# A change to a kernel

A Trainium2 kernel in raw Bass. Each change is traced through the code before it is run; then its result is given, and at the end why.

## The inputs

From the reference program:

~~~python
kernel_name = 'mk_audio_tower_d2_tok_audfeat512_r4_27d2d0'
~~~

The reference program's inputs, by name, type and shape:

~~~text
x: float32 [64, 375, 2]
L0_tok_W: float32 [256, 128]
L0_tok_b: float32 [128]
L0_tok_gamma: float32 [128]
L0_tok_beta: float32 [128]
L0_attn_proxy: float32 [16, 128]
L0_ffn_W_q: float32 [128, 1024]
L0_ffn_keys: float32 [8, 64, 2, 64]
L0_ffn_down_embed: float32 [16384, 128]
L0_ffn_up_embed: float32 [16384, 128]
L1_attn_We1: float32 [512, 128]
L1_attn_be1: float32 [512]
L1_attn_We2: float32 [128, 512]
L1_attn_be2: float32 [128]
L1_attn_Wk1: float32 [512, 128]
L1_attn_bk1: float32 [512]
L1_attn_Wk2: float32 [256, 512]
L1_attn_bk2: float32 [256]
L1_ffn_gate_w: float32 [128, 8]
L1_ffn_gate_b: float32 [8]
L1_ffn_w1: float32 [8, 128, 256]
L1_ffn_b1: float32 [8, 256]
L1_ffn_w2: float32 [8, 256, 128]
L1_ffn_b2: float32 [8, 128]
~~~

## The kernel

This version passes the check below. Parts that the changes do not touch are left out, as marked.

~~~python
from contextlib import ExitStack
import concourse.bass as bass
from concourse import mybir
F32 = mybir.dt.float32
ALU = mybir.AluOpType
ACT = mybir.ActivationFunctionType
AX = mybir.AxisListType
D = 128
CLIPS, PATCHES = 64, 4
BLOCK = 128
TILES = CLIPS * PATCHES // 128
PROXIES = 16
HEADS, KEYS, DKEY, TOPK = 8, 64, 64, 16
GROUPS, GHEADS = 2, 4
SCORED = ((0, 1), (1, 2), (2, 4), (4, 6), (6, 8))
WEIGHED = ((0, 4), (4, 6), (6, 8))
HIDDEN = 512
CH = HIDDEN // 128
EXPERTS, FCH = 8, 2
BIASES_AT = (5, 2)
NORMS = 5
TOK_EPS, LN_EPS = 1e-3, 1e-5
REMOVED = -3.4028234663852886e38
TAKEN = 3.0e38
RECTS = [(i, max(i, 1), TOPK // (i + 1)) for i in (0, 1, 2, 4, 8)]
PAIRS = sum(ni * nj for _, ni, nj in RECTS)
# ... lines 27 to 29 left out
ROWS = dict(up=D, b2=D)
# ... lines 31 to 37 left out
def build(nc, patches_in, tok_w_in, tok_b_in, const_in, later_in, rows_in, keyw_in, mlpw_in, w1_in, w2_in, out):
    with ExitStack() as ctx:
        def sb(name, shape):
            return ctx.enter_context(nc.sbuf_tensor(name, shape, F32))
        def bank(name):
            return ctx.enter_context(nc.psum_tensor(name, [128, 512], F32))
        def sem(name):
            return ctx.enter_context(nc.semaphore(name))
# ... lines 46 to 49 left out
        RC, n_rows = columns(ROWS)
# ... lines 51 to 54 left out
        const = sb("const", [128, n_const])
        later = sb("later", [128, n_later])
        rows = sb("rows", [PAIRS, n_rows])
# ... lines 58 to 61 left out
        ident, gamma, beta = const[:, CC["ident"]], const[:, CC["gamma"]], const[:, CC["beta"]]
        causal, proxy_t = const[:, CC["causal"]], const[:, CC["proxy"]]
        beta_col = const[:, CC["beta_col"]]
        other_clip = later[:, LC["clip"]]
# ... lines 66 to 68 left out
        wk2_t = mlpw[:, MC["wk2"]].rearrange("h (c d) -> h c d", c=CH)
        ones = sb("ones", [128, 128])
        eps = sb("eps", [128, 2])
        proxy_c = sb("proxy_c", [128, PROXIES])
        keymat = sb("keymat", [128, HEADS, 2, KEYS])
        stats = sb("stats", [128, TILES, NORMS, 6])
        mv = sb("mv", [128, TILES, NORMS, 2])
# ... lines 76 to 85 left out
        kappa = sb("kappa", [128, TILES])
        h = sb("h", [128, TILES, 4, D])
        h_bias = sb("h_bias", [128, TILES, D])
        xn = sb("xn", [128, TILES, 2, D])
        xt = sb("xt", [128, TILES, 2, 128])
        negmax = sb("negmax", [128, TILES, 3])
        total = sb("total", [128, TILES, 3])
        inv = sb("inv", [128, TILES, 3])
# ... lines 94 to 97 left out
        scores = sb("scores", [128, TILES, HEADS, 2, KEYS])
        rest = sb("rest", [128, TILES, HEADS, 2, KEYS])
        best = sb("best", [128, TILES, HEADS, 2, TOPK])
        pairs = sb("pairs", [128, TILES, HEADS, PAIRS])
        shifted = sb("shifted", [128, TILES, HEADS, PAIRS])
        expo = sb("expo", [128, TILES, HEADS, PAIRS])
# ... lines 104 to 114 stand in the diff
        gelu_t = sb("gelu_t", [PAIRS, TILES, 128])
        expert_t = sb("expert_t", [PAIRS, TILES, 128])
        hk = sb("hk", [128, TILES, CH, 128])
        he = sb("he", [128, TILES, CH, 128])
        kq = sb("kq", [128, TILES, 2, 128])
        embs = sb("embs", [128, TILES, D])
        logits = sb("logits", [128, TILES, 128])
        clip_p = sb("clip_p", [128, TILES, 128])
        clip_t = sb("clip_t", [128, TILES, 128])
# ... lines 124 to 134 left out
        chain = [bank(f"chain{t}") for t in range(TILES)]
        wide = [bank(f"wide{i}") for i in range(6)]
        patches_s = [sem(f"patches_in{t}") for t in range(TILES)]
        keyw_s = [sem(f"keyw_in{b}") for b in range(2)]
        tok_w_s, tok_b_s, const_s, later_s, rows_s, mlpw_s, w1_s, w2_s, stored = (
            sem(n) for n in ("tok_w_in", "tok_b_in", "const_in", "later_in", "rows_in", "mlpw_in",
                             "w1_in", "w2_in", "stored"))
        consts_set, busy_set, bias_rows_set = sem("consts_set"), sem("busy_set"), sem("bias_rows_set")
        proxy_mean_done, proxy_c_ready = sem("proxy_mean_done"), sem("proxy_c_ready")
        keymat_done, keymat_ready = sem("keymat_done"), sem("keymat_ready")
        stats_ready, var_ready, lnvar_ready, rstd_ready, h_ready, xn_ready, xt_done, xt_ready = (
            each(n) for n in ("stats_ready", "var_ready", "lnvar_ready", "rstd_ready", "h_ready",
                              "xn_ready", "xt_done", "xt_ready"))
        proj_done, scaled_ready, rstd_diag_ready, h0_t_done, h0_t_ready, h0_centred_ready, rstd_sq_ready = (
            sem(n) for n in ("proj_done", "scaled_ready", "rstd_diag_ready", "h0_t_done", "h0_t_ready",
                             "h0_centred_ready", "rstd_sq_ready"))
        (prods_done, prods_t_done, prod_max, prods_ready, prods_t_ready, mix_ready, mix_sum, mix_inv,
         mix_t_done, mix_t_ready, att_done, att_ready, att_out, total_diag_ready, z_done, z_ready,
         kappa_ready) = (sem(n) for n in (
            "prods_done", "prods_t_done", "prod_max", "prods_ready", "prods_t_ready", "mix_ready", "mix_sum",
            "mix_inv", "mix_t_done", "mix_t_ready", "att_done", "att_ready", "att_out", "total_diag_ready",
# ... lines 156 to 168 stand in the diff
        (key_done, query_done, embs_done, key_ready,
         query_ready, embs_ready, logits_done, logits_ready, logit_max, clip_ready, clip_inv,
         clip_t_done, clip_t_ready, clip_out) = (sem(n) for n in (
            "key_done", "query_done", "embs_done",
            "key_ready", "query_ready", "embs_ready", "logits_done", "logits_ready", "logit_max",
            "clip_ready", "clip_inv", "clip_t_done", "clip_t_ready", "clip_out"))
        (gate_done, gate_ready, gate_sorted, gate_two, gate_neg_ready, gate_left_ready,
         gate_exp_ready, gate_w_ready, gate_sum, gate_inv, gate_t_done, gate_t_ready, b2_done,
         hid_done, hid_ready, expert_done, gate_raw_ready, b2_ready) = (sem(n) for n in (
# ... lines 178 to 182 left out
        h_bias_ready = sem("h_bias_ready")
        score_bank = [(wide[0], wide[1], wide[4], wide[5], wide[2]),
                      (wide[3], wide[0], wide[1], wide[5], wide[2])]
        fold_bank = [wide[2], wide[3]]
        down_bank = wide[4]
        prods_bank = (wide[4], wide[5])
# ... lines 189 to 194 stand in the diff
        block = ctx.enter_context(nc.Block())
        @block.sync
# ... lines 197 to 203 stand in the diff
            sp.dma_start(rows[:, :], rows_in).then_inc(rows_s, 16)
            sp.dma_start(mlpw[:, :], mlpw_in).then_inc(mlpw_s, 16)
            sp.dma_start(w1[:, :, :, :], w1_in).then_inc(w1_s, 16)
            sp.dma_start(w2[:, :, :, :], w2_in).then_inc(w2_s, 16)
            for t in range(TILES):
                sp.wait_ge(acc_ready[t], EXPERTS)
                sp.dma_start(out[t * 128:(t + 1) * 128, :], acc[:, t, EXPERTS, :]).then_inc(stored, 16)
            sp.wait_ge(stored, 16 * TILES)
        @block.gpsimd
        def _(pool):
            pool.memset(ones[:, :], 1.0).then_inc(consts_set, 1)
            pool.memset(eps[:, 0:1], TOK_EPS).then_inc(consts_set, 1)
            pool.memset(eps[:, 1:2], LN_EPS).then_inc(consts_set, 1)
            for t in range(TILES):
                pool.memset(gate[:, t, EXPERTS:16], REMOVED).then_inc(consts_set, 1)
            def build_pairs(t, g):
                hs = slice(g * GHEADS, (g + 1) * GHEADS)
                pool.wait_ge(best16, 2 * HEADS * t + 2 * GHEADS * (g + 1))
                at = 0
                for i0, ni, nj in RECTS:
                    shape = [128, GHEADS, ni, nj]
                    pool.tensor_tensor(
                        pairs[:, t, hs, at:at + ni * nj].rearrange("p h (i j) -> p h i j", j=nj),
                        best[:, t, hs, 0, i0:i0 + ni].unsqueeze(3).to_broadcast(shape),
                        best[:, t, hs, 1, 0:nj].unsqueeze(2).to_broadcast(shape),
# ... lines 229 to 238 stand in the diff
                    ALU.subtract).then_inc(shifted_ready, 1)
            def take_pairs(t):
                h0, h1 = WEIGHED[0]
                hs = slice(h0, h1)
# ... lines 243 to 263 stand in the diff
                pool.wait_ge(h_ready[t], 3)
                pool.tensor_tensor(h_bias[:, t, :], h[:, t, 2, :], later[:, LC["be2"]],
                                   ALU.add).then_inc(h_bias_ready, 1)
            def centre_h0(t):
                pool.wait_ge(h_ready[t], 1)
                pool.wait_ge(var_ready[t], 2)
                pool.tensor_tensor(h0_centred[:, t, :], h[:, t, 0, :],
                                   mv[:, t, 1, 0:1].to_broadcast([128, D]), ALU.subtract)\
                    .then_inc(h0_centred_ready, 1)
            def spread_total(t):
                if t == 0:
                    pool.wait_ge(const_s, 16)
                pool.wait_ge(mix_sum, t + 1)
                pool.tensor_tensor(total_diag[:, t, :], ident, total[:, t, 0:1].to_broadcast([128, 128]),
                                   ALU.mult).then_inc(total_diag_ready, 1)
            centre_h0(0)
            spread_total(0)
            centre_h0(1)
# ... lines 282 to 298 stand in the diff
            def stay_warm(n, bank=wide[5]):
                for _ in range(n):
                    nc.tensor.matmul(bank[:, 0:256], busy[:, 0:128], busy[:, :],
                                     start=True, stop=True)
            def token_bias(t):
# ... lines 304 to 306 left out
                nc.tensor.matmul(chain[t][:, 0:D], ones[:, :], bias_rows[:, :], start=True, stop=False)
            def project(t):
# ... lines 309 to 311 left out
                for c in range(2):
                    last = nc.tensor.matmul(chain[t][:, 0:D], patches[:, t, c, :],
                                            tok_w[:, c, :], start=False, stop=(c == 1))
                last.then_inc(proj_done, 1)
            def proxy_mean():
                pe.wait_ge(const_s, 16)
# ... lines 318 to 368 left out
            def key_scores(t, q):
                h0, h1 = SCORED[q]
# ... lines 371 to 374 left out
                if t == 0:
                    pe.wait_ge(keymat_ready, (h1 - 1) // GHEADS + 1)
# ... lines 377 to 383 left out
            def down(t):
                if t == 0:
                    pe.wait_ge(later_s, 16)
                    pe.wait_ge(scores_ready, 3)
                pe.wait_ge(z_ready, t + 1)
                nc.tensor.matmul(down_bank[:, t * 64:t * 64 + PAIRS], z_t[:, t, :], later[:, LC["down"]],
                                 start=True, stop=True).then_inc(down_done, 1)
            def turn_gelu(t):
                pe.wait_ge(gelu_ready, TILES)
                nc.tensor.transpose(down_bank[0:PAIRS, 128 + t * 128:256 + t * 128], gelu[:, t, :], ident)\
                    .then_inc(gelu_t_done, 1)
            def sum_heads(t, n):
                h0, h1 = WEIGHED[n]
# ... lines 397 to 411 stand in the diff
                    pe.wait_ge(mlpw_s, 16)
                else:
                    pe.wait_ge(hid_ready, 3)
                units = ((0, 1), (2, 3), (0, 1, 2, 3))[i]
                for c, u in enumerate(units):
                    last = nc.tensor.matmul(mlp_bank[t][i][:, c * 128:(c + 1) * 128],
# ... lines 418 to 435 stand in the diff
                for c in range(c0, c1):
                    last = nc.tensor.matmul(mlp_bank[t][2][:, 0:D], he[:, t, c, :], we2_t[:, c, :],
# ... lines 438 to 448 stand in the diff
                    .then_inc(clip_t_done, 1)
# ... lines 450 to 457 stand in the diff
                                 start=True, stop=True).then_inc(gate_done, 1)
            def expert_hidden(t, e):
# ... lines 460 to 464 left out
                for f in range(FCH):
                    last = nc.tensor.matmul(hid_bank[n % len(hid_bank)][:, f * 128:(f + 1) * 128],
                                            w1[:, e, f, :], xt[:, t, 1, :], start=True, stop=True)
                last.then_inc(hid_done, 1)
# ... lines 469 to 474 stand in the diff
                if before:
                    pe.wait_ge(acc_ready[before[-1][0]], before[-1][1] + 1)
# ... lines 477 to 479 left out
                for f in range(FCH):
                    last = nc.tensor.matmul(to[:, 0:D], hid[:, t, e, f, :],
                                            w2[:, e, f, :], start=(f == 0), stop=(f == FCH - 1))
                last.then_inc(expert_done, 1)
# ... lines 484 to 534 left out
            turn_gelu(0)
            turn_gelu(1)
# ... lines 537 to 557 stand in the diff
            expert_up(1)
            expert_hidden(0, 1)
# ... lines 560 to 563 left out
            turn_x(1, 2)
            expert_output(0, 2)
# ... lines 566 to 573 stand in the diff
            turn_gate(0)
            values(1, 0, 4)
# ... lines 576 to 605 left out
        @block.scalar
        def _(act):
# ... lines 608 to 619 stand in the diff
                                     scale=-0.5).then_inc(rstd_ready[t], 1)
            def spread_rstd(t):
                if t == 0:
                    act.wait_ge(const_s, 16)
                act.wait_ge(rstd_ready[t], 1)
                nc.scalar.activation(rstd_diag[:, t, :], ident, ACT.Copy, scale=rstd[:, t, 0:1])\
                    .then_inc(rstd_diag_ready, 1)
            def keep_h0_t(t):
                act.wait_ge(h0_t_done, t + 1)
                nc.scalar.activation(h0_t[:, t, :], chain[t][:, 128:256], ACT.Identity, bias=beta_col)\
                    .then_inc(h0_t_ready, 1)
            def square_rstd(t):
                act.wait_ge(lnvar_ready[t], 2)
                nc.scalar.activation(rstd_sq[:, t:t + 1], lnvar[:, t, 1:2], ACT.Exp, scale=-1.0)\
                    .then_inc(rstd_sq_ready, 1)
            def keep_z_t(t):
                act.wait_ge(z_done, t + 1)
                nc.scalar.activation(z_t[:, t, :], z_bank[t][:, 256:384], ACT.Copy).then_inc(z_ready, 1)
# ... lines 638 to 651 left out
            def keep_keymat(b):
                act.wait_ge(keymat_done, GHEADS * (b + 1))
                nc.scalar.activation(
                    keymat[:, b * GHEADS:(b + 1) * GHEADS, :, :].rearrange("f h a k -> f (h a k)"),
                    fold_bank[b][:, :], ACT.Copy).then_inc(keymat_ready, 1)
            def keep_scores(t, q):
                h0, h1 = SCORED[q]
                act.wait_ge(scores_done, len(SCORED) * t + q + 1)
                nc.scalar.activation(
                    scores[:, t, h0:h1, :, :].rearrange("p h a k -> p (h a k)"),
                    score_bank[t][q][:, 0:(h1 - h0) * 2 * KEYS], ACT.Copy).then_inc(scores_ready, 1)
            def expert_gelus():
                act.wait_ge(down_done, TILES)
                act.wait_ge(kappa_ready, TILES)
                for t in range(TILES):
                    nc.scalar.activation(gelu[:, t, :], down_bank[:, t * 64:t * 64 + PAIRS], ACT.Gelu,
                                         scale=kappa[:, t:t + 1]).then_inc(gelu_ready, 1)
                nc.scalar.preload_act_table_set("natural_log_exp_and_others")
            def keep_gelu_t():
                act.wait_ge(gelu_t_done, TILES)
# ... lines 672 to 688 stand in the diff
                for c, u in enumerate(((0, 1), (2, 3), (0, 1, 2, 3))[i]):
                    nc.scalar.activation(to[:, t, u, :], mlp_bank[t][i][:, c * 128:(c + 1) * 128],
                                         ACT.Relu, bias=bias[:, u:u + 1]).then_inc(mlp_ready[i], 1)
            def keep_keys(t):
                act.wait_ge(key_done, t + 1)
                nc.scalar.activation(kq[:, t, 0, :], mlp_bank[t][0][:, 0:128], ACT.Identity,
# ... lines 695 to 701 stand in the diff
                nc.scalar.activation(embs[:, t, :], mlp_bank[t][2][:, 0:D], ACT.Copy)\
# ... lines 703 to 709 stand in the diff
                act.wait_ge(clip_t_done, t + 1)
                nc.scalar.activation(clip_t[:, t, :], chain[t][:, 128:256], ACT.Copy)\
                    .then_inc(clip_t_ready, 1)
            def gate_softmax(t):
                act.wait_ge(gate_neg_ready, t + 1)
                nc.scalar.activation(gate_exp[:, t, :], gate[:, t, 0:EXPERTS], ACT.Exp,
                                     bias=gate_neg[:, t:t + 1]).then_inc(gate_exp_ready, 1)
            def keep_gate_t(t):
                act.wait_ge(gate_t_done, t + 1)
                nc.scalar.activation(gate_t[:, t, :], chain[t][0:EXPERTS, 0:128], ACT.Copy)\
                    .then_inc(gate_t_ready, 1)
            def expert_relu(t, e):
                n = EXPERTS * t + e
                act.wait_ge(hid_done, n + 1)
                for f in range(FCH):
                    unit = e * FCH + f
                    last = nc.scalar.activation(
                        hid[:, t, e, f, :], hid_bank[n % len(hid_bank)][:, f * 128:(f + 1) * 128],
                        ACT.Relu, bias=b1[:, unit:unit + 1])
                last.then_inc(hid_ready, 1)
# ... lines 730 to 765 left out
            keep_scores(1, 3)
            keep_scores(1, 4)
# ... lines 768 to 804 stand in the diff
            expert_relu(0, 1)
            log_var(1, 3)
# ... lines 807 to 810 left out
            mlp_relu(1, 0)
            mlp_relu(1, 2)
# ... lines 813 to 835 left out
        @block.vector
        def _(dve):
# ... lines 838 to 851 stand in the diff
                dve.wait_ge(proj_done, t + 1)
                nc.vector.bn_stats(stats[:, t, 0, :], chain[t][:, 0:D]).then_inc(stats_ready[t], 1)
            def token_centre(t):
                if t == 0:
                    dve.wait_ge(const_s, 16)
                dve.wait_ge(var_ready[t], 1)
                nc.vector.scalar_tensor_tensor(scaled[:, t, :], chain[t][:, 0:D], mv[:, t, 0, 0:1],
                                               gamma, ALU.subtract, ALU.mult)\
                    .then_inc(scaled_ready, 1)
            def token_out(t):
                dve.wait_ge(scaled_ready, t + 1)
                dve.wait_ge(rstd_ready[t], 1)
                nc.vector.scalar_tensor_tensor(h[:, t, 0, :], scaled[:, t, :], rstd[:, t, 0:1],
                                               beta, ALU.mult, ALU.add).then_inc(h_ready[t], 1)
            def centre_proxy():
                dve.wait_ge(proxy_mean_done, 1)
                nc.vector.scalar_tensor_tensor(proxy_c[:, :], proxy_bank[:, 0:PROXIES], -1.0 / D, proxy_t,
                                               ALU.mult, ALU.add).then_inc(proxy_c_ready, 1)
            def proxy_max(t):
                dve.wait_ge(prods_done, t + 1)
                nc.vector.tensor_reduce(negmax[:, t, 0:1], chain[t][:, 256:256 + PROXIES],
                                        axis=AX.X, op=ALU.max, negate=True).then_inc(prod_max, 1)
# ... lines 874 to 912 left out
            def last_keys(t, hd):
                for a in range(2):
                    dve.wait_ge(rest_ready, 2 * HEADS * t + 2 * hd + a + 1)
                    nc.vector.max(best[:, t, hd, a, 8:16], rest[:, t, hd, a, :]).then_inc(best16, 1)
            def first_pairs(t, h0):
                dve.wait_ge(pairs_ready, len(RECTS) * (GROUPS * t + h0 // GHEADS + 1))
                for hd in (h0, h0 + 1):
                    nc.vector.max(pair_top[:, t, hd, 0:8], pairs[:, t, hd, :]).then_inc(pair8, 1)
            def strike_pairs(t, h0):
                for hd in (h0, h0 + 1):
                    dve.wait_ge(pair8, HEADS * t + hd + 1)
                    nc.vector.match_replace(left8[:, t, hd, :], pair_top[:, t, hd, 0:8],
                                            pairs[:, t, hd, :], REMOVED).then_inc(left8_ready, 1)
            def last_pairs(t, h0):
                for hd in (h0, h0 + 1):
                    dve.wait_ge(left8_ready, HEADS * t + hd + 1)
                    nc.vector.max(pair_top[:, t, hd, 8:16], left8[:, t, hd, :]).then_inc(pair16, 1)
            def drop_pairs(t, h0):
                for hd in (h0, h0 + 1):
                    dve.wait_ge(pair16, HEADS * t + hd + 1)
                    nc.vector.match_replace(left16[:, t, hd, :], pair_top[:, t, hd, 8:16],
                                            left8[:, t, hd, :], REMOVED).then_inc(left16_ready, 1)
            def pair_weights(t, n):
# ... lines 936 to 957 stand in the diff
                    dve.wait_ge(gelu_t_ready, 1)
                nc.vector.tensor_tensor(expert_t[:, t, :], chain[t][0:PAIRS, 0:128], gelu_t[:, t, :],
                                        ALU.mult).then_inc(expert_t_ready, 1)
            def add_experts(t):
# ... lines 962 to 971 stand in the diff
                dve.wait_ge(logits_done, t + 1)
# ... lines 973 to 980 stand in the diff
                nc.vector.reciprocal(inv[:, t, 1:2], total[:, t, 1:2]).then_inc(clip_inv, 1)
            def add_clip(t):
                dve.wait_ge(clip_out, t + 1)
                dve.wait_ge(clip_inv, t + 1)
                dve.wait_ge(h_bias_ready, t + 1)
                nc.vector.scalar_tensor_tensor(h[:, t, 3, :], chain[t][:, 256:384], inv[:, t, 1:2],
                                               h_bias[:, t, :], ALU.mult, ALU.add)\
                    .then_inc(h_ready[t], 1)
            def gate_copy(t):
                dve.wait_ge(gate_done, t + 1)
                nc.vector.tensor_tensor(gate[:, t, 0:EXPERTS], chain[t][:, 0:EXPERTS],
# ... lines 992 to 996 left out
            def gate_strike(t):
                dve.wait_ge(gate_sorted, t + 1)
                nc.vector.tensor_scalar(gate_neg[:, t:t + 1], gate_top[:, t, 0:1], -1.0, None,
                                        ALU.mult).then_inc(gate_neg_ready, 1)
# ... lines 1001 to 1107 left out
            first_pairs(0, 4)
            strike_pairs(0, 4)
            last_pairs(0, 4)
# ... lines 1111 to 1126 stand in the diff
            last_keys(1, 1)
            expert_mix(0)
# ... lines 1129 to 1135 stand in the diff
            variance(0, 3)
# ... lines 1137 to 1142 stand in the diff
            strike_keys(1, 5)
            last_keys(1, 5)
            first_keys(1, 6)
# ... lines 1146 to 1154 left out
            first_pairs(1, 2)
            strike_pairs(1, 2)
            last_pairs(1, 2)
# ... lines 1158 to 1182 stand in the diff
            gate_strike(0)
            add_experts(1)
# ... lines 1185 to 1188 left out
            gate_total(0)
            gate_inverse(0)
            gate_scale(0)
# ... lines 1192 to 1198 stand in the diff
            add_expert(0, 3)
            clip_inverse(1)
            add_clip(1)
# ... lines 1202 to 1226 left out
def kernel(**inputs):
# ... lines 1228 to 1243 left out
    keys = np.zeros((2, DKEY, HEADS, 2, KEYS), np.float32)
# ... lines 1245 to 1288 left out
~~~

## The check

Each version is built for the chip and then run in the instruction-level simulator with its race detector on. The run must end, and the outputs must be finite and agree with the reference within bounds. A version can fail by a data race, a semaphore race, a deadlock, NaN or inf, wrong values, a read of memory that it has not written, or a refusal by the build. The simulator fills memory that was never written with NaN and refuses most reads of bytes that still belong to an earlier tile.

## Change 1, to the kernel above

~~~diff
--- before.py
+++ after.py
@@ -104,11 +104,16 @@
         left8 = sb("left8", [128, TILES, HEADS, PAIRS])
         left16 = sb("left16", [128, TILES, HEADS, PAIRS])
         pair_top = sb("pair_top", [128, TILES, HEADS, TOPK])
-        chosen = sb("chosen", [128, TILES, HEADS, PAIRS])
         norm16 = sb("norm16", [128, TILES, HEADS])
         inv16 = sb("inv16", [128, TILES, HEADS])
         taken = sb("taken", [128, TILES, WEIGHED[0][1], PAIRS])
-        negbest = sb("negbest", [128, TILES, HEADS])
+        top_shift = sb("top_shift", [128, TILES, HEADS, TOPK])
+        weight = sb("weight", [128, TILES, HEADS, PAIRS])
+        joined = sb("joined", [128, 2, PAIRS])
+        paired = sb("paired", [128, 2, PAIRS])
+        halves = sb("halves", [128, PAIRS])
+        clip_diag = sb("clip_diag", [128, 128])
+        clip_eps = sb("clip_eps", [128, 1])
         top_exp = sb("top_exp", [128, TILES, HEADS, TOPK])
         share = sb("share", [128, TILES, HEADS, PAIRS])
         gelu = sb("gelu", [128, TILES, PAIRS])
@@ -156,13 +161,15 @@
             "z_done", "z_ready", "kappa_ready"))
         gelu_t_done, gelu_t_ready = sem("gelu_t_done"), sem("gelu_t_ready")
         (scores_done, down_done, scores_ready, gelu_ready, best8, rest_ready, best16, pairs_ready,
-         shifted_ready, expo_ready, pair8, left8_ready, pair16, left16_ready, taken_ready, negbest_ready,
+         shifted_ready, expo_ready, pair8, left8_ready, pair16, left16_ready, taken_ready, top_shift_ready, top_exp_ready,
          norm16_ready, inv16_ready, expert_w_done, expert_t_ready, up_done) = (sem(n) for n in (
             "scores_done", "down_done", "scores_ready", "gelu_ready", "best8", "rest_ready",
             "best16", "pairs_ready", "shifted_ready", "expo_ready", "pair8", "left8_ready",
-            "pair16", "left16_ready", "taken_ready", "negbest_ready", "norm16_ready", "inv16_ready",
+            "pair16", "left16_ready", "taken_ready", "top_shift_ready", "top_exp_ready", "norm16_ready", "inv16_ready",
             "expert_w_done", "expert_t_ready", "up_done"))
-        chosen_ready = [sem(f"chosen_ready{n}") for n in range(len(WEIGHED))]
+        weight_ready = [sem(f"weight_ready{n}") for n in range(len(WEIGHED))]
+        joined_ready, paired_ready, halves_ready, clip_diag_ready, clip_eps_ready, query_half = (sem(n) for n in (
+            "joined_ready", "paired_ready", "halves_ready", "clip_diag_ready", "clip_eps_ready", "query_half"))
         share_ready = [sem(f"share_ready{n}") for n in range(len(WEIGHED))]
         mlp_done = [sem(f"mlp_done{i}") for i in range(3)]
         mlp_ready = [sem(f"mlp_ready{i}") for i in range(3)]
@@ -189,6 +196,9 @@
         proxy_bank = wide[1]
         z_bank = (wide[0], wide[3])
         mlp_bank = [(wide[4], chain[t], wide[5]) for t in range(TILES)]
+        query_bank = (wide[1], chain[1])
+        residual_bank = wide[3]
+        logit_bank = wide[2]
         hid_bank = (wide[0], wide[1], wide[4])
         expert_bank = [(wide[2], wide[3]) * 3 + (wide[5], wide[2]),
                        (wide[3], wide[5], wide[2], chain[0]) * 2]
@@ -197,7 +207,6 @@
         def _(sp):
             sp.dma_start(tok_w[:, :, :], tok_w_in).then_inc(tok_w_s, 16)
             sp.dma_start(patches[:, 1, :, :], patches_in[1, :, :, :]).then_inc(patches_s[1], 16)
-            sp.dma_start(const[:, :], const_in).then_inc(const_s, 16)
             for b in range(2):
                 sp.dma_start(keyw[:, b, :, :], keyw_in[b, :, :, :]).then_inc(keyw_s[b], 16)
             sp.dma_start(later[:, :], later_in).then_inc(later_s, 16)
@@ -229,10 +238,6 @@
                         ALU.add).then_inc(pairs_ready, 1)
                     at += ni * nj
                 pool.wait_ge(pairs_ready, len(RECTS) * (GROUPS * t + g + 1))
-                if g == 0:
-                    pool.wait_ge(kappa_ready, t + 1)
-                pool.tensor_scalar(negbest[:, t, hs], pairs[:, t, hs, 0], kappa[:, t:t + 1], -1.0,
-                                   ALU.mult, ALU.mult).then_inc(negbest_ready, 1)
                 pool.tensor_tensor(
                     shifted[:, t, hs, :], pairs[:, t, hs, :],
                     pairs[:, t, hs, 0:1].to_broadcast([128, GHEADS, PAIRS]),
@@ -243,21 +248,48 @@
                 pool.wait_ge(left16_ready, HEADS * t + h1)
                 pool.tensor_scalar(taken[:, t, :, :], left16[:, t, hs, :], REMOVED, None,
                                    ALU.is_equal).then_inc(taken_ready, 1)
-            def pair_weights(t):
-                h0, h1 = WEIGHED[0]
-                hs = slice(h0, h1)
-                pool.wait_ge(taken_ready, t + 1)
-                pool.wait_ge(expo_ready, GROUPS * t + (h1 - 1) // GHEADS + 1)
-                pool.tensor_tensor(chosen[:, t, hs, :], taken[:, t, :, :], expo[:, t, hs, :],
-                                   ALU.mult).then_inc(chosen_ready[0], 1)
+            def shift_top(t, n):
+                h0, h1 = WEIGHED[n]
+                pool.wait_ge(pair16, HEADS * t + h1)
+                pool.tensor_tensor(
+                    top_shift[:, t, h0:h1, :], pair_top[:, t, h0:h1, :],
+                    pair_top[:, t, h0:h1, 0:1].to_broadcast([128, h1 - h0, TOPK]),
+                    ALU.subtract).then_inc(top_shift_ready, 1)
             def divide(t, n):
                 hs = slice(*WEIGHED[n])
-                pool.wait_ge(chosen_ready[n], t + 1)
+                pool.wait_ge(expo_ready, GROUPS * t + (hs.stop - 1) // GHEADS + 1)
                 pool.wait_ge(inv16_ready, len(WEIGHED) * t + n + 1)
                 pool.tensor_tensor(
-                    share[:, t, hs, :], chosen[:, t, hs, :],
+                    weight[:, t, hs, :], expo[:, t, hs, :],
                     inv16[:, t, hs].unsqueeze(2).to_broadcast([128, hs.stop - hs.start, PAIRS]),
-                    ALU.mult).then_inc(share_ready[n], 1)
+                    ALU.mult).then_inc(weight_ready[n], 1)
+            def pair_weights(t):
+                hs = slice(*WEIGHED[0])
+                pool.wait_ge(taken_ready, t + 1)
+                pool.wait_ge(weight_ready[0], t + 1)
+                pool.tensor_tensor(share[:, t, hs, :], taken[:, t, :, :], weight[:, t, hs, :],
+                                   ALU.mult).then_inc(share_ready[0], 1)
+            def join_heads(t):
+                pool.wait_ge(share_ready[0], t + 1)
+                pool.tensor_tensor(joined[:, :, :], share[:, t, 0:2, :], share[:, t, 2:4, :], ALU.add)\
+                    .then_inc(joined_ready, 1)
+            def join_more(t):
+                pool.wait_ge(share_ready[1], t + 1)
+                pool.wait_ge(joined_ready, 1)
+                pool.tensor_tensor(paired[:, :, :], joined[:, :, :], share[:, t, 4:6, :], ALU.add)\
+                    .then_inc(paired_ready, 1)
+            def join_halves(t):
+                pool.wait_ge(paired_ready, 1)
+                pool.tensor_tensor(halves[:, :], paired[:, 0, :], paired[:, 1, :], ALU.add)\
+                    .then_inc(halves_ready, 1)
+            def spread_clip_total():
+                pool.wait_ge(clip_ready, 1)
+                pool.tensor_tensor(clip_diag[:, :], ident, total[:, 0, 1:2].to_broadcast([128, 128]),
+                                   ALU.mult).then_inc(clip_diag_ready, 1)
+            def scale_clip_eps():
+                pool.wait_ge(clip_ready, 1)
+                pool.tensor_scalar(clip_eps[:, :], total[:, 0, 1:2], total[:, 0, 1:2], LN_EPS,
+                                   ALU.mult, ALU.mult).then_inc(clip_eps_ready, 1)
             def add_value_bias(t):
                 if t == 0:
                     pool.wait_ge(later_s, 16)
@@ -282,17 +314,30 @@
             spread_total(1)
             build_pairs(0, 0)
             build_pairs(0, 1)
+            shift_top(0, 0)
             take_pairs(0)
+            divide(0, 0)
             pair_weights(0)
-            divide(0, 0)
+            shift_top(0, 1)
             divide(0, 1)
+            shift_top(0, 2)
+            divide(0, 2)
             add_value_bias(0)
+            spread_clip_total()
+            scale_clip_eps()
             build_pairs(1, 0)
             build_pairs(1, 1)
+            shift_top(1, 0)
             take_pairs(1)
+            divide(1, 0)
             pair_weights(1)
-            divide(1, 0)
+            join_heads(1)
+            shift_top(1, 1)
             divide(1, 1)
+            join_more(1)
+            join_halves(1)
+            shift_top(1, 2)
+            divide(1, 2)
             add_value_bias(1)
         @block.tensor
         def _(pe):
@@ -397,15 +442,23 @@
                 pe.wait_ge(share_ready[n], t + 1)
                 for hd in range(h0, h1):
                     last = nc.tensor.matmul(chain[t][0:PAIRS, 0:128], share[:, t, hd, :], ident,
-                                            start=(hd == 0), stop=(hd == HEADS - 1))
+                                            start=(t == 0 and hd == 0), stop=(hd == HEADS - 1))
                 if h1 == HEADS:
                     last.then_inc(expert_w_done, 1)
+            def sum_halves(t):
+                pe.wait_ge(halves_ready, 1)
+                nc.tensor.matmul(chain[t][0:PAIRS, 0:128], halves[:, :], ident, start=True, stop=False)
+            def residual_up():
+                pe.wait_ge(h_ready[0], 2)
+                pe.wait_ge(scores_ready, len(SCORED) * TILES)
+                nc.tensor.matmul(residual_bank[:, 0:128], ident, h[:, 0, 1, :], start=True, stop=False)
             def expert_up(t):
                 pe.wait_ge(expert_t_ready, t + 1)
                 if t == 0:
                     pe.wait_ge(rows_s, 16)
-                nc.tensor.matmul(chain[t][:, 256:384], expert_t[:, t, :], rows[0:PAIRS, RC["up"]],
-                                 start=True, stop=True).then_inc(up_done, 1)
+                to = residual_bank[:, 0:128] if t == 0 else chain[t][:, 256:384]
+                nc.tensor.matmul(to, expert_t[:, t, :], rows[0:PAIRS, RC["up"]],
+                                 start=(t == 1), stop=True).then_inc(up_done, 1)
             def mlp_hidden(t, i):
                 pe.wait_ge(xt_ready[t], 1)
                 if t == 0:
@@ -418,18 +471,21 @@
                                             (wk1_t, we1_t)[i // 2][:, u * 128:(u + 1) * 128],
                                             xt[:, t, 0, :], start=True, stop=True)
                 last.then_inc(mlp_done[i], 1)
-            def project_half(t, half, done):
-                for c in range(CH):
+            def project_half(t, half, to, c0, c1):
+                for c in range(c0, c1):
                     if c % 2 == 0:
                         pe.wait_ge(mlp_ready[c // 2], 2 * (t + 1))
-                    last = nc.tensor.matmul(mlp_bank[t][half][:, 0:128],
-                                            wk2_t[:, c, half * D:(half + 1) * D],
+                    last = nc.tensor.matmul(to[:, 0:128], wk2_t[:, c, half * D:(half + 1) * D],
                                             hk[:, t, c, :], start=(c == 0), stop=(c == CH - 1))
-                last.then_inc(done, 1)
-            def keys(t):
-                project_half(t, 0, key_done)
-            def queries(t):
-                project_half(t, 1, query_done)
+                return last
+            def keys(t, c0, c1):
+                last = project_half(t, 0, mlp_bank[t][0], c0, c1)
+                if c1 == CH:
+                    last.then_inc(key_done, 1)
+            def queries(t, c0, c1):
+                last = project_half(t, 1, query_bank[t], c0, c1)
+                if c1 == CH:
+                    last.then_inc(query_done, 1)
             def values(t, c0, c1):
                 if c0 == 0:
                     pe.wait_ge(mlp_ready[2], CH * (t + 1))
@@ -438,11 +494,15 @@
                                             start=(c == 0), stop=(c == CH - 1))
                 if c1 == CH:
                     last.then_inc(embs_done, 1)
+            def mask_logits():
+                pe.wait_ge(scores_ready, len(SCORED) * TILES)
+                nc.tensor.matmul(logit_bank[:, 0:128], ident, other_clip, start=True, stop=False)
             def clip_logits(t):
                 pe.wait_ge(key_ready, t + 1)
                 pe.wait_ge(query_ready, t + 1)
-                nc.tensor.matmul(chain[t][:, 0:128], kq[:, t, 1, :], kq[:, t, 0, :],
-                                 start=True, stop=True).then_inc(logits_done, 1)
+                to = logit_bank if t == 0 else chain[t]
+                nc.tensor.matmul(to[:, 0:128], kq[:, t, 1, :], kq[:, t, 0, :],
+                                 start=(t == 1), stop=True).then_inc(logits_done, 1)
             def turn_clip(t):
                 pe.wait_ge(clip_ready, t + 1)
                 nc.tensor.transpose(chain[t][:, 128:256], clip_p[:, t, :], ident)\
@@ -450,8 +510,15 @@
             def clip_output(t):
                 pe.wait_ge(clip_t_ready, t + 1)
                 pe.wait_ge(embs_ready, t + 1)
-                nc.tensor.matmul(chain[t][:, 256:384], clip_t[:, t, :], embs[:, t, :],
-                                 start=True, stop=True).then_inc(clip_out, 1)
+                to = residual_bank if t == 0 else chain[t]
+                nc.tensor.matmul(to[:, 256:384], clip_t[:, t, :], embs[:, t, :],
+                                 start=(t == 1), stop=True).then_inc(clip_out, 1)
+            def residual_clip():
+                pe.wait_ge(clip_diag_ready, 1)
+                pe.wait_ge(h_bias_ready, 1)
+                pe.wait_ge(xn_ready[0], 1)
+                nc.tensor.matmul(residual_bank[:, 256:384], clip_diag[:, :], h_bias[:, 0, :],
+                                 start=True, stop=False)
             def gate_logits(t):
                 pe.wait_ge(xt_ready[t], 2)
                 nc.tensor.matmul(chain[t][:, 0:EXPERTS], xt[:, t, 1, :], later[:, LC["gate"]],
@@ -469,6 +536,8 @@
             def expert_output(t, e):
                 if t == 0 and e == 0:
                     pe.wait_ge(w2_s, 16)
+                if t == 0 and e == 1:
+                    pe.wait_ge(h_ready[0], 4)
                 to = expert_bank[t][e]
                 before = [(p, b) for p in range(t + 1) for b in range(e if p == t else EXPERTS)
                           if expert_bank[p][b] is to]
@@ -537,21 +606,25 @@
             sum_heads(0, 0)
             sum_heads(0, 1)
             sum_heads(0, 2)
+            residual_up()
             expert_up(0)
             turn_x(0, 2)
             mlp_hidden(0, 0)
             mlp_hidden(0, 1)
             mlp_hidden(0, 2)
-            keys(0)
-            queries(0)
+            keys(0, 0, 2)
+            queries(0, 0, 2)
+            mask_logits()
+            keys(0, 2, 4)
+            queries(0, 2, 4)
             values(0, 0, 2)
             clip_logits(0)
             values(0, 2, 4)
             turn_clip(0)
+            residual_clip()
             clip_output(0)
-            sum_heads(1, 0)
+            sum_halves(1)
             turn_x(0, 3)
-            sum_heads(1, 1)
             sum_heads(1, 2)
             gate_logits(0)
             expert_hidden(0, 0)
@@ -566,8 +639,8 @@
             mlp_hidden(1, 0)
             mlp_hidden(1, 1)
             mlp_hidden(1, 2)
-            keys(1)
-            queries(1)
+            keys(1, 0, 4)
+            queries(1, 0, 4)
             expert_output(0, 3)
             expert_hidden(0, 4)
             clip_logits(1)
@@ -608,12 +681,16 @@
             act.dma_start(patches[:, 0, :, :], patches_in[0, :, :, :]).then_inc(patches_s[0], 16)
             act.wait_ge(bias_rows_set, 1)
             act.dma_start(bias_rows[0:1, :], tok_b_in).then_inc(tok_b_s, 16)
+            act.dma_start(const[:, :], const_in).then_inc(const_s, 16)
             nc.scalar.preload_act_table_set("natural_log_exp_and_others")
             def log_var(t, n):
                 act.wait_ge(var_ready[t], n + 1)
-                e = 0 if n == 0 else 1
+                bias = eps[:, 0:1] if n == 0 else eps[:, 1:2]
+                if t == 0 and n == 4:
+                    act.wait_ge(clip_eps_ready, 1)
+                    bias = clip_eps[:, 0:1]
                 nc.scalar.activation(lnvar[:, t, n:n + 1], mv[:, t, n, 1:2], ACT.Ln,
-                                     bias=eps[:, e:e + 1]).then_inc(lnvar_ready[t], 1)
+                                     bias=bias).then_inc(lnvar_ready[t], 1)
             def inverse_std(t, n):
                 act.wait_ge(lnvar_ready[t], n + 1)
                 nc.scalar.activation(rstd[:, t, n:n + 1], lnvar[:, t, n:n + 1], ACT.Exp,
@@ -672,17 +749,26 @@
                 nc.scalar.activation(gelu_t[:, :, :].rearrange("p t n -> p (t n)"),
                                      down_bank[0:PAIRS, 128:384], ACT.Copy).then_inc(gelu_t_ready, 1)
             def pair_exp(t, g):
+                act.wait_ge(kappa_ready, t + 1)
                 act.wait_ge(shifted_ready, GROUPS * t + g + 1)
                 hs = slice(g * GHEADS, (g + 1) * GHEADS)
                 nc.scalar.activation(expo[:, t, hs, :], shifted[:, t, hs, :], ACT.Exp,
                                      scale=kappa[:, t:t + 1])\
                     .then_inc(expo_ready, 1)
-            def weight_sum(t, hd):
-                act.wait_ge(negbest_ready, GROUPS * t + hd // GHEADS + 1)
-                act.wait_ge(pair16, HEADS * t + hd + 1)
-                nc.scalar.activation(top_exp[:, t, hd, :], pair_top[:, t, hd, :], ACT.Exp,
-                                     bias=negbest[:, t, hd:hd + 1], scale=kappa[:, t:t + 1],
-                                     accum_out=norm16[:, t, hd:hd + 1]).then_inc(norm16_ready, 1)
+            def top_exps(t, n):
+                h0, h1 = WEIGHED[n]
+                act.wait_ge(kappa_ready, t + 1)
+                act.wait_ge(top_shift_ready, len(WEIGHED) * t + n + 1)
+                nc.scalar.activation(top_exp[:, t, h0:h1, :], top_shift[:, t, h0:h1, :], ACT.Exp,
+                                     scale=kappa[:, t:t + 1]).then_inc(top_exp_ready, 1)
+            def keep_h2():
+                act.wait_ge(up_done, 1)
+                nc.scalar.activation(h[:, 0, 2, :], residual_bank[:, 0:128], ACT.Copy).then_inc(h_ready[0], 1)
+            def keep_h3():
+                act.wait_ge(clip_out, 1)
+                act.wait_ge(clip_inv, 1)
+                nc.scalar.activation(h[:, 0, 3, :], residual_bank[:, 256:384], ACT.Copy,
+                                     scale=inv[:, 0, 1:2]).then_inc(h_ready[0], 1)
             def mlp_relu(t, i):
                 to, bias = ((hk, bk1), (he, be1))[i // 2]
                 act.wait_ge(mlp_done[i], t + 1)
@@ -695,7 +781,7 @@
                                      bias=bk2[:, 0:1]).then_inc(key_ready, 1)
             def keep_queries(t):
                 act.wait_ge(query_done, t + 1)
-                nc.scalar.activation(kq[:, t, 1, :], mlp_bank[t][1][:, 0:128], ACT.Identity,
+                nc.scalar.activation(kq[:, t, 1, :], query_bank[t][:, 0:128], ACT.Identity,
                                      bias=bk2[:, 1:2]).then_inc(query_ready, 1)
             def keep_embs(t):
                 act.wait_ge(embs_done, t + 1)
@@ -703,7 +789,8 @@
                     .then_inc(embs_ready, 1)
             def clip_softmax(t):
                 act.wait_ge(logit_max, t + 1)
-                nc.scalar.activation(clip_p[:, t, :], logits[:, t, :], ACT.Exp,
+                source = logit_bank[:, 0:128] if t == 0 else logits[:, t, :]
+                nc.scalar.activation(clip_p[:, t, :], source, ACT.Exp,
                                      bias=negmax[:, t, 1:2], accum_out=total[:, t, 1:2])\
                     .then_inc(clip_ready, 1)
             def keep_clip_t(t):
@@ -768,37 +855,28 @@
             keep_gelu_t()
             pair_exp(0, 0)
             pair_exp(0, 1)
-            weight_sum(0, 0)
-            weight_sum(0, 1)
-            weight_sum(0, 2)
-            weight_sum(0, 3)
-            weight_sum(0, 4)
-            weight_sum(0, 5)
-            weight_sum(0, 6)
-            weight_sum(0, 7)
+            top_exps(0, 0)
+            top_exps(0, 1)
+            top_exps(0, 2)
+            keep_h2()
             log_var(0, 3)
             inverse_std(0, 3)
             keep_xt(0, 2)
             mlp_relu(0, 0)
-            mlp_relu(0, 1)
             mlp_relu(0, 2)
             keep_keys(0)
             pair_exp(1, 0)
             keep_queries(0)
             pair_exp(1, 1)
-            weight_sum(1, 0)
-            weight_sum(1, 1)
-            weight_sum(1, 2)
+            top_exps(1, 0)
+            top_exps(1, 1)
             clip_softmax(0)
             keep_embs(0)
             keep_clip_t(0)
-            weight_sum(1, 3)
-            weight_sum(1, 4)
-            weight_sum(1, 5)
+            keep_h3()
+            top_exps(1, 2)
             log_var(0, 4)
             inverse_std(0, 4)
-            weight_sum(1, 6)
-            weight_sum(1, 7)
             keep_xt(0, 3)
             expert_relu(0, 0)
             gate_softmax(0)
@@ -838,14 +916,20 @@
             dve.memset(busy[:, :], 1.0).then_inc(busy_set, 1)
             dve.memset(bias_rows[:, :], 0.0).then_inc(bias_rows_set, 1)
             def h_stats(t, n):
-                dve.wait_ge(h_ready[t], n)
-                nc.vector.bn_stats(stats[:, t, n, :], h[:, t, n - 1, :]).then_inc(stats_ready[t], 1)
+                if t == 0 and n >= 3:
+                    source = residual_bank[:, (n - 3) * 256:(n - 3) * 256 + 128]
+                    dve.wait_ge(up_done if n == 3 else clip_out, 1)
+                else:
+                    source = h[:, t, n - 1, :]
+                    dve.wait_ge(h_ready[t], n)
+                nc.vector.bn_stats(stats[:, t, n, :], source).then_inc(stats_ready[t], 1)
             def variance(t, n):
                 dve.wait_ge(stats_ready[t], n + 1)
                 nc.vector.bn_aggr(mv[:, t, n, :], stats[:, t, n, :]).then_inc(var_ready[t], 1)
             def normalize(t, n):
                 dve.wait_ge(rstd_ready[t], n + 1)
-                nc.vector.tensor_scalar(xn[:, t, n - 3, :], h[:, t, n - 1, :], mv[:, t, n, 0:1],
+                source = h[:, t, n - 1, :] if t == 1 else residual_bank[:, (n - 3) * 256:(n - 3) * 256 + 128]
+                nc.vector.tensor_scalar(xn[:, t, n - 3, :], source, mv[:, t, n, 0:1],
                                         rstd[:, t, n:n + 1], ALU.subtract, ALU.mult)\
                     .then_inc(xn_ready[t], 1)
             def token_stats(t):
@@ -936,22 +1020,19 @@
                 h0, h1 = WEIGHED[n]
                 hs = slice(h0, h1)
                 dve.wait_ge(left16_ready, HEADS * t + h1)
-                dve.wait_ge(expo_ready, GROUPS * t + (h1 - 1) // GHEADS + 1)
-                nc.vector.scalar_tensor_tensor(chosen[:, t, hs, :], left16[:, t, hs, :], REMOVED,
-                                               expo[:, t, hs, :], ALU.is_equal, ALU.mult)\
-                    .then_inc(chosen_ready[n], 1)
+                dve.wait_ge(weight_ready[n], t + 1)
+                nc.vector.scalar_tensor_tensor(share[:, t, hs, :], left16[:, t, hs, :], REMOVED,
+                                               weight[:, t, hs, :], ALU.is_equal, ALU.mult)\
+                    .then_inc(share_ready[n], 1)
+            def weight_total(t, n):
+                h0, h1 = WEIGHED[n]
+                dve.wait_ge(top_exp_ready, len(WEIGHED) * t + n + 1)
+                nc.vector.tensor_reduce(norm16[:, t, h0:h1], top_exp[:, t, h0:h1, :], axis=AX.X,
+                                        op=ALU.add).then_inc(norm16_ready, 1)
             def weight_inverse(t, n):
                 h0, h1 = WEIGHED[n]
-                dve.wait_ge(norm16_ready, HEADS * t + h1)
+                dve.wait_ge(norm16_ready, len(WEIGHED) * t + n + 1)
                 nc.vector.reciprocal(inv16[:, t, h0:h1], norm16[:, t, h0:h1]).then_inc(inv16_ready, 1)
-            def divide(t, n):
-                hs = slice(*WEIGHED[n])
-                dve.wait_ge(chosen_ready[n], t + 1)
-                dve.wait_ge(inv16_ready, len(WEIGHED) * t + n + 1)
-                nc.vector.tensor_tensor(
-                    share[:, t, hs, :], chosen[:, t, hs, :],
-                    inv16[:, t, hs].unsqueeze(2).to_broadcast([128, hs.stop - hs.start, PAIRS]),
-                    ALU.mult).then_inc(share_ready[n], 1)
             def expert_mix(t):
                 dve.wait_ge(expert_w_done, t + 1)
                 if t == 0:
@@ -962,10 +1043,10 @@
                 dve.wait_ge(up_done, t + 1)
                 nc.vector.tensor_tensor(h[:, t, 2, :], chain[t][:, 256:384], h[:, t, 1, :], ALU.add)\
                     .then_inc(h_ready[t], 1)
-            def mlp_relu():
-                dve.wait_ge(mlp_done[1], 2)
+            def mlp_relu(t):
+                dve.wait_ge(mlp_done[1], t + 1)
                 for c, u in enumerate((2, 3)):
-                    nc.vector.tensor_scalar(hk[:, 1, u, :], mlp_bank[1][1][:, c * 128:(c + 1) * 128],
+                    nc.vector.tensor_scalar(hk[:, t, u, :], mlp_bank[t][1][:, c * 128:(c + 1) * 128],
                                             bk1[:, u:u + 1], 0.0, ALU.add, ALU.max)\
                         .then_inc(mlp_ready[1], 1)
             def mask_logits(t):
@@ -973,8 +1054,13 @@
                 nc.vector.tensor_tensor(logits[:, t, :], chain[t][:, 0:128], other_clip, ALU.add)\
                     .then_inc(logits_ready, 1)
             def clip_max(t):
-                dve.wait_ge(logits_ready, t + 1)
-                nc.vector.tensor_reduce(negmax[:, t, 1:2], logits[:, t, :], axis=AX.X, op=ALU.max,
+                if t == 0:
+                    source = logit_bank[:, 0:128]
+                    dve.wait_ge(logits_done, 1)
+                else:
+                    source = logits[:, t, :]
+                    dve.wait_ge(logits_ready, 1)
+                nc.vector.tensor_reduce(negmax[:, t, 1:2], source, axis=AX.X, op=ALU.max,
                                         negate=True).then_inc(logit_max, 1)
             def clip_inverse(t):
                 dve.wait_ge(clip_ready, t + 1)
@@ -1111,16 +1197,18 @@
             drop_pairs(0, 4)
             first_pairs(0, 6)
             strike_pairs(0, 6)
-            weight_inverse(0, 0)
-            pair_weights(0, 1)
             last_pairs(0, 6)
             drop_pairs(0, 6)
+            weight_total(0, 0)
+            weight_inverse(0, 0)
+            weight_total(0, 1)
             weight_inverse(0, 1)
+            pair_weights(0, 1)
+            weight_total(0, 2)
+            weight_inverse(0, 2)
             pair_weights(0, 2)
             first_keys(1, 0)
-            weight_inverse(0, 2)
             strike_keys(1, 0)
-            divide(0, 2)
             last_keys(1, 0)
             first_keys(1, 1)
             strike_keys(1, 1)
@@ -1129,7 +1217,6 @@
             first_keys(1, 2)
             strike_keys(1, 2)
             last_keys(1, 2)
-            add_experts(0)
             first_keys(1, 3)
             h_stats(0, 3)
             strike_keys(1, 3)
@@ -1137,6 +1224,7 @@
             last_keys(1, 3)
             first_keys(1, 4)
             normalize(0, 3)
+            mlp_relu(0)
             strike_keys(1, 4)
             last_keys(1, 4)
             first_keys(1, 5)
@@ -1158,25 +1246,25 @@
             drop_pairs(1, 2)
             first_pairs(1, 4)
             strike_pairs(1, 4)
-            mask_logits(0)
             clip_max(0)
             last_pairs(1, 4)
             drop_pairs(1, 4)
             clip_inverse(0)
-            pair_weights(1, 1)
             first_pairs(1, 6)
             strike_pairs(1, 6)
-            add_clip(0)
-            weight_inverse(1, 0)
             h_stats(0, 4)
             variance(0, 4)
             last_pairs(1, 6)
             drop_pairs(1, 6)
+            weight_total(1, 0)
+            weight_inverse(1, 0)
+            weight_total(1, 1)
             weight_inverse(1, 1)
+            pair_weights(1, 1)
+            weight_total(1, 2)
+            weight_inverse(1, 2)
             pair_weights(1, 2)
             normalize(0, 4)
-            weight_inverse(1, 2)
-            divide(1, 2)
             expert_mix(1)
             gate_copy(0)
             gate_order(0)
@@ -1192,7 +1280,7 @@
             normalize(1, 3)
             add_expert(0, 0)
             add_expert(0, 1)
-            mlp_relu()
+            mlp_relu(1)
             add_expert(0, 2)
             mask_logits(1)
             clip_max(1)
~~~

### Trace

1. Hunks in order.
- Buffers: `chosen` and `negbest` go. `top_shift`, `weight`, `joined`, `paired`, `halves`, `clip_diag` and `clip_eps` come.
- Semaphores: `top_shift_ready`, `top_exp_ready`, `weight_ready`, `joined_ready`, `paired_ready`, `halves_ready`, `clip_diag_ready`, `clip_eps_ready`; `query_half` is made, with no printed use.
- Banks: `query_bank` = (wide[1], chain[1]), `residual_bank` = wide[3], `logit_bank` = wide[2].
- The `const` DMA moves from sync to the scalar queue.
- Pool: negbest leaves `build_pairs`; `shift_top`, reordered `divide`/`pair_weights`, joins for t=1, `spread_clip_total` and `scale_clip_eps` come in, with a new call order.
- PE: t=1 heads 0..5 are summed through `halves`; the t=0 residuals accumulate in wide[3]; the mask accumulates in wide[2]; keys and queries are split.
- ACT: `top_exps` replaces `weight_sum`; `keep_h2` and `keep_h3` are new; one `mlp_relu(0, 1)` leaves.
- DVE: PSUM sources for t=0 stats, normalize and max; `weight_total`; `mlp_relu(0)`; removal of add_experts(0), add_clip(0), mask_logits(0) and the divides.

2. Space: `top_shift` is 2*8*16*4 = 1024 bytes per partition. `weight` is the size of the removed `chosen`. `clip_diag` is 512 bytes, and the joined buffers are a few hundred each. Growth is small.

3. `const` on the scalar queue: readers still wait `const_s` at 16, and one DMA feeds it. It is issued after `act.wait_ge(bias_rows_set, 1)`, which DVE meets near its start with its second memset. No cycle there.

4. Is the t=0 softmax chain live? `build_pairs(0, 0)` and `build_pairs(0, 1)` leave `shifted_ready` at 2. Pool then runs `shift_top(0, 0)` (pair16 >= 4, raising top_shift_ready to 1) and `take_pairs(0)` (left16 >= 4). ACT `top_exps(0, 0)` needs top_shift_ready 1 and gives top_exp_ready 1. DVE `weight_total(0, 0)` follows with norm16_ready 1, then inv16_ready 1. Pool `divide(0, 0)` needs expo_ready (4-1)//4+1 = 1 and inv16 1. For n=1, pool issues `shift_top(0, 1)` (pair16 >= 6) before `divide(0, 1)` (expo 2, inv16 2). DVE `pair_weights(0, 1)` waits weight_ready[1] >= 1 only after both its inverses for n=0 and n=1. For n=2 the pattern repeats with pair16 8. This chain runs.

5. PE flags: `residual_up` starts wide[3] columns 0:128, and `expert_up(0)` uses start=False, so it adds. The Trainium skill's PSUM page says a `first_mm` matmul clears bits over the whole bank but not data. `residual_clip` later starts columns 256:384, after the first group has ended. It waits `h_bias_ready` 1 (behind h_ready[0] 3, so keep_h2 is done) and `xn_ready[0]` 1 (normalize(0, 3) is done). The contents of columns 0:128 are no longer needed. For t=1, `sum_halves` starts chain[1] and `sum_heads(1, 2)` adds heads 6 and 7; heads 0..5 are inside `halves`: 0+2+4 and 1+3+5. Arithmetic closes.

6. Can two engines read wide[3] together? `keep_h2` on ACT waits `up_done` 1, and DVE `h_stats(0, 3)` waits `up_done` 1. No wait orders them against each other. The Trainium skill's PSUM page counts two engines reading one bank and quadrant at once as a collision. `keep_h3` and `h_stats(0, 4)` have the same shape after `clip_out`. Whether the simulator's detector reports read against read is not shown. This stays a possible fault.

7. wide[3] reuse: `expert_output(0, 1)` waits h_ready[0] >= 4, covering token_out, the attention output, keep_h2 and keep_h3. The last DVE read, normalize(0, 4), precedes xt_ready[0] 2, on which the expert hidden work rests. Ordered.

8. Query bank wide[1] and logit bank wide[2]: `residual_up` waits scores_ready 10, so every ACT read of the score banks is over before queries(0) or the mask writes. `mlp_ready[1]` gets 2 from DVE per tile, as `project_half` asks at c=2. Closed on those waits.

9. Does Pool still progress to tile 1? Its order is now:
`divide(0, 2)`, `add_value_bias(0)`, `spread_clip_total()`, `scale_clip_eps()`, `build_pairs(1, 0)`, `build_pairs(1, 1)`.
`add_value_bias(0)` waits h_ready[0] 3. ACT `keep_h2` comes after `top_exps(0, 2)` with up_done 1, so it is met. `spread_clip_total` then executes `pool.wait_ge(clip_ready, 1)`.

10. Who raises `clip_ready`? Only `clip_softmax` on ACT, `.then_inc(clip_ready, 1)`. The printed ACT order is:
`keep_keys(0)`, `pair_exp(1, 0)`, `keep_queries(0)`, `pair_exp(1, 1)`, `top_exps(1, 0)`, `top_exps(1, 1)`, `clip_softmax(0)`.
`pair_exp(1, 0)` waits `shifted_ready` at GROUPS*1+0+1 = 3.

11. Who brings `shifted_ready` to 3? The increment is `ALU.subtract).then_inc(shifted_ready, 1)` inside Pool's `build_pairs`, once per call. After the two t=0 calls it is 2. The third is in `build_pairs(1, 0)`, which stands behind `spread_clip_total` in Pool's program. So Pool waits for clip_ready 1, and ACT waits for shifted_ready 3 before reaching the instruction that gives clip_ready. A wait on a queue holds everything behind it.

12. Is there an escape? Before the change nothing between `add_value_bias(0)` and `build_pairs(1, 0)` waited on the clip softmax. Even past pair_exp, `keep_queries(0)` and `top_exps(1, 0)` stand before the softmax, and the latter also needs Pool's `shift_top(1, 0)`. PE stops too: queries cannot be kept, so `clip_logits(0)` waits query_ready. DVE stops at `first_pairs(1, ...)` on pairs_ready. Both call lists around the cycle are printed, so no left-out line stands between these calls.

13. Remaining places: `keep_h3` scales (total*h_bias + clip product) by 1/total, and `clip_eps` is total²*1e-5, which matches a layer norm of the scaled value. Operands are legal: Pool touches only SBUF.

14. Ranking: the Pool–ACT cycle is certain on every schedule. The read-read bank overlap of step 6 comes earlier in time but rests on timing and on an unshown detector rule. The forecast is a run that stops with Pool at clip_ready and ACT at shifted_ready.

Verdict before the run: it deadlocks (chance of passing: 2 in 100).

### Result

The version failed with a data race.

~~~text
PsumBankConflict: PSUM bank conflict (core 0): Activation READ(wide3) and the earlier DVE READ(wide3) both use PSUM bank 5, partitions 0-31, and nothing orders them: the earlier instruction is DVE instruction #145 and engine Activation is only synchronized with DVE instructions through #136.
Prior Instruction I-1039 : DVE BNStats wait:S[up_done]>=1 out=[dt.float32@stats_set+18:[[60, 128], [1, 6]]] in=[dt.float32@wide3_set:[[512, 128], [1, 128]]]  update:S[stats_ready0]++1
Current Instruction I-620 : ACT Activation wait:S[up_done]>=1 out=[dt.float32@h_set+256:[[1024, 128], [1, 128]]] in=[dt.float32@wide3_set:[[512, 128], [1, 128]], 0, 1, 0] func=ActivationFunctionType.Copy  update:S[h_ready0]++1
~~~

## Trying a fix

Step 6: `keep_h2` (I-620) and `h_stats(0, 3)` (I-1039) both read `wide3` behind `up_done` only; `keep_h3` repeats it. ACT must wait for statistics 4 and 5. Steps 9 to 12's cycle also needs cutting, including `top_exps(1, 1)`, whose Pool shift stands behind `divide(1, 0)`.

~~~diff
--- before.py
+++ after.py
@@ -324,10 +324,10 @@
             divide(0, 2)
             add_value_bias(0)
-            spread_clip_total()
-            scale_clip_eps()
             build_pairs(1, 0)
             build_pairs(1, 1)
             shift_top(1, 0)
             take_pairs(1)
+            spread_clip_total()
+            scale_clip_eps()
             divide(1, 0)
             pair_weights(1)
@@ -764,7 +764,9 @@
             def keep_h2():
                 act.wait_ge(up_done, 1)
+                act.wait_ge(stats_ready[0], 4)
                 nc.scalar.activation(h[:, 0, 2, :], residual_bank[:, 0:128], ACT.Copy).then_inc(h_ready[0], 1)
             def keep_h3():
                 act.wait_ge(clip_out, 1)
+                act.wait_ge(stats_ready[0], 5)
                 act.wait_ge(clip_inv, 1)
                 nc.scalar.activation(h[:, 0, 3, :], residual_bank[:, 256:384], ACT.Copy,
@@ -870,9 +872,9 @@
             pair_exp(1, 1)
             top_exps(1, 0)
-            top_exps(1, 1)
             clip_softmax(0)
             keep_embs(0)
             keep_clip_t(0)
             keep_h3()
+            top_exps(1, 1)
             top_exps(1, 2)
             log_var(0, 4)
~~~

Each ACT copy now follows the DVE statistics, while each DVE normalize follows ACT's later `rstd_ready`. Pool finishes both tile 1 pair builds, `shift_top(1, 0)` and `take_pairs(1)` before waiting for `clip_ready`; ACT asks for `shift_top(1, 1)` only after `keep_h3`. The order of `top_exps` calls and all counts are unchanged. The remaining risk is another bank or ordering fault in left-out lines that the first message hid. Chance of passing: 77 in 100.

The patched version passed the check.

The run confirms that the patched version has no fault the check reports; it was not run on a chip. The two `stats_ready[0]` waits cure the read overlap, and the moved calls take out the cycle. No run tested either group alone, so the need for the moves rests on the printed waits. The patch gives up the overlap of each ACT copy with the DVE statistics, and Pool's clip work now follows the tile 1 pair builds. Waiting in `h_stats` for `h_ready[0]` 3 and 4 would order the reads too (not run).

## Why change 1 failed

The rule comes from the Trainium skill's PSUM page and the check enforces it: two engines must not access one bank and quadrant at once, two reads included. A wait on the same PE increment does not order two readers.

A chip would be harmed whenever the reads overlap: the page reports an error and wrong data for ScalarE reads beside VectorE reads. In the kernel before the change, only DVE read this result, in `add_experts(0)`, and the statistics came from SBUF `h`.

The trace in hindsight. Step 6 found the exact pair, then left it as "a possible fault", and step 14 ranked it below the deadlock because it "rests on timing and on an unshown detector rule". Both grounds were weak. The two printed waits on `up_done` leave the reads unordered on every schedule, and the PSUM page names reads against reads; the check runs a race detector.

The order was also printed. Pool reaches `pool.wait_ge(clip_ready, 1)` only after `add_value_bias(0)` sees h_ready[0] at 3, and that third increment is `keep_h2` itself. The racing read therefore always comes before the cycle can close.

The cycle of steps 9 to 12 holds by the printed lines (not run: the race stopped the simulation first). Step 12 missed a further cycle: `top_exps(1, 1)`, ahead of the softmax, needs `shift_top(1, 1)`, which Pool reaches only after `divide(1, 0)`; that waits for `inv16_ready` 4, which DVE gives only after `h_stats(0, 4)` has seen `clip_out`, and `clip_out` needs the softmax. The patched version lacks both: `build_pairs(1, 0)`, `build_pairs(1, 1)` and `shift_top(1, 0)` precede `spread_clip_total()`, and `top_exps(1, 1)`, which needs a Pool shift behind `divide(1, 0)`, now follows `keep_h3()`.

To carry over. When a change lets a second engine access a PSUM bank and quadrant that another engine uses, check that waits order the two, directly or through other instructions, even if both only read; waiting on the same producer does not order them. When two faults stand, see which one the other's waits need to pass first.
